# A change to a kernel

A Trainium2 kernel in raw Bass. Each change is traced through the code before it is run; then its result is given, and at the end why.

## The inputs

From the reference program:

~~~python
kernel_name = 'mk_flamingo_gated_d1_seqx_r4_f73c15'
~~~

The reference program's inputs, by name, type and shape:

~~~text
x: float32 [64, 128, 256]
ctx_768: float32 [64, 128, 192]
g_xattn: float32 [1]
g_ffn: float32 [1]
L0_xattn_wq: float32 [256, 256]
L0_xattn_bq: float32 [256]
L0_xattn_wk: float32 [192, 256]
L0_xattn_bk: float32 [256]
L0_xattn_wv: float32 [192, 256]
L0_xattn_bv: float32 [256]
L0_xattn_wo: float32 [256, 256]
L0_xattn_bo: float32 [256]
L0_ffn_router_w: float32 [32, 256]
L0_ffn_router_b: float32 [32]
L0_ffn_weights1: float32 [32, 256, 64]
L0_ffn_bias1: float32 [32, 64]
L0_ffn_weights2: float32 [32, 64, 256]
L0_ffn_bias2: float32 [32, 256]
~~~

## The kernel

This version passes the check below. Parts that the changes do not touch are left out, as marked.

~~~python
import concourse.bass as bass
from concourse import mybir
from concourse.alu_op_type import AluOpType as ALU
from contextlib import ExitStack
F32, F16, BF16 = mybir.dt.float32, mybir.dt.float16, mybir.dt.bfloat16
U32, I32 = mybir.dt.uint32, mybir.dt.int32
ACT = mybir.ActivationFunctionType
X = mybir.AxisListType.X
P = 128
BATCHES, D, DC = 64, 256, 192
HEADS, DH = 16, 16
E, H = 32, 64
# ... lines 13 to 15 left out
TOKENS = BATCHES * P
# ... lines 17 to 20 left out
CH = 4
# ... lines 22 to 27 left out
ROW = D + 4
REGION = TOKENS + 2 * P
PADS = (E // 2) * REGION
ROWS = PADS + P
TILES_PAD = P
TILES = TOKENS // P + E
PACK = 4
NG = 8
NT = 16
PAIRS = TILES // 2
NOBODY = 1 << 20
PADS_AT = 8
SLICE = E // GROUPS
class Group:
    def __init__(self, off):
        self.off = off
        self.par, self.tri = off % 2, off % 3
    def plus(self, d):
        return Group(self.off + d)
    def real(self):
        return 0 <= self.off < GROUPS
    def count(self, per, k=0):
        return self.off * per + k
    def halved(self, per, k=0):
        return (self.off // 2) * per + k
    def thirds(self, per, k=0):
        return (self.off // 3) * per + k
def wait(eng, sem, value):
    if isinstance(value, int) and value <= 0:
        return
    eng.wait_ge(sem, value)
def build(nc, x, ctx_t, g2, wq, bq, wk, bk, wv, bv, wo, bo, rw, rb, w1, b1, w2, b2, out):
    es = ExitStack()
    with es:
        def sb(name, shape, dt=F32):
            return es.enter_context(nc.sbuf_tensor(name, shape, dt))
        def pb(name):
            return es.enter_context(nc.psum_tensor(name, [P, 512], F32))
        def sem(name):
            return es.enter_context(nc.semaphore(name))
        q_image = nc.dram_tensor("q_image", [2, KT, 2, DH, HP, GT], F16, kind="Internal").ap()
        k_image = nc.dram_tensor("k_image", [2, KT, 2, DH, HP, GT], F16, kind="Internal").ap()
        rows = nc.dram_tensor("expert_rows", [ROWS, ROW], F32, kind="Internal").ap()
        ident = sb("ident", [P, P])
        tri = sb("tri", [P, P], BF16)
        ones = sb("ones", [P, P], BF16)
# ... lines 74 to 77 left out
        sign_e = sb("sign_e", [P, E])
        base_e = sb("base_e", [P, E])
        run = sb("run", [P, E])
# ... lines 81 to 98 left out
        pad = sb("pad", [P, ROW])
# ... lines 100 to 136 left out
        lg = sb("lg", [P, GB, E])
# ... lines 138 to 140 left out
        hot = sb("hot", [P, GB, E])
        hots = sb("hots", [P, GB, E], BF16)
        posn = sb("posn", [P, GB, E])
        pos = sb("pos", [P, GB])
        posi = sb("posi", [P, GB], U32)
        ids = sb("ids", [P, GB], I32)
        cnt = sb("cnt", [P, E])
        til = sb("til", [P, E])
        end = sb("end", [P, E])
        zero_e = sb("zero_e", [P, E])
        zero_ids = sb("zero_ids", [P, GB], I32)
        eps_c = sb("eps_c", [P, GB])
        minus = sb("minus", [P, GB])
        group_c = sb("group_c", [P, GB], I32)
        carry_p = sb("carry_p", [P, 8])
        carry_v = sb("carry_v", [P, 4])
        jcol = sb("jcol", [P, 1])
        iota_e = sb("iota_e", [P, E])
# ... lines 159 to 169 stand in the diff
        yr = xn2[:].rearrange("p (a u) n -> p a u n", a=2)
        ido = posn[:].rearrange("p b e -> p (b e)")[:, 0:NG].bitcast(U32)
        yo = [buf[:, 2 * u:2 * u + 2, :] for buf in (xin, xn) for u in range(2)]
        gn = (yin_flat.rearrange("p (a u n) -> p a u n", a=2, u=2),
              xres[:].rearrange("p (a u) n -> p a u n", a=2))
        gx = qs[:].rearrange("p a k t -> p (a k t)").rearrange("p (g a u k t) -> p g a u k t", g=2, a=2, u=2, k=KT)
        hs = ks[:].rearrange("p a k t -> p (a k t)")[:, 0:4 * P].rearrange("p (g u t) -> p g u t", g=2, u=2)
        S = [pb("S0"), pb("S1")]
        ST = [pb("ST0"), pb("ST1")]
        AV = [pb("AV0"), pb("AV1")]
        M = [pb("M0"), pb("M1")]
        names = """consts w_in w_in2 w_in3 bqk_in w_raw8 w_hi w_lo g_in tanh_done bias_in bv_wide bvwo_ready
        gb_a gb_done row_in pool_set av_set b2_w b2_hi b2_lo
        ln1_st ln1_mv ln1_sm xn_done y_hi y_t xt_ready xt_hi xt_lo q_ready q_hi q_lo k_ready k_hi k_lo
        v_ready v_done
        s_ready s_max mt_ready m_done st_ready exp_done av_ready av_out o_ready nrm_r nrm_done at_ready
# ... lines 186 to 192 stand in the diff
        y_in = [sem("y_in0"), sem("y_in1")]
        xr_in = [sem("xr_in0"), sem("xr_in1")]
        ew_in = sem("ew_in")
        q_out = sem("q_out")
        k_out = sem("k_out")
        stk = [sem("stk0"), sem("stk1"), sem("stk2")]
# ... lines 199 to 205 stand in the diff
        Q_AT = {4: 0, 5: 1}
        K_AT = {7: 0, 8: 1}
        ROUTE_AT = 3
        RANKS_AT = 11
        X2_AT = {12: 1, 14: 0}
        block = es.enter_context(nc.Block())
# ... lines 212 to 223 stand in the diff
        def tiles_schedule(fstep, lead):
            def pairs(p):
                def get(d):
                    j = p + d
                    return (j, j % 2, j % (NG // 2), j // (NG // 2)) if 0 <= j < PAIRS else None
                return get
            for p in range(-lead, PAIRS + 3):
                fstep(pairs(p))
        @block.sync
        def _(sp):
            def load_x(a):
                if not a.real():
                    return
                wait(sp, s_["xn_done"], a.count(1))
                sp.dma_start(xin[:, :, :],
                             x[a.count(GB):a.count(GB, GB), :, :].rearrange("b p n -> p b n")).then_inc(x_in[a.par], 16)
# ... lines 240 to 247 left out
            sp.dma_start(bo_b[:, :], bo.partition_broadcast(P)).then_inc(s_["bias_in"], 16)
            sp.dma_start(b2raw[:, 1, :], b1).then_inc(s_["bias_in"], 16)
            sp.dma_start(b2raw[:, 0, :], b2).then_inc(s_["bias_in"], 16)
            sp.dma_start(rw_raw[:, :, :], rw.rearrange("(t p) n -> p t n", p=P)).then_inc(s_["bias_in"], 16)
            sp.dma_start(rb_b[:, :], rb.partition_broadcast(P)).then_inc(s_["bias_in"], 16)
            sp.dma_start(wraw2[:, 2:4, :], wo.rearrange("(t p) n -> p t n", p=P)).then_inc(s_["w_in3"], 16)
            sp.wait_ge(s_["pool_set"], 1)
            sp.dma_start(rows[PADS:PADS + P, :], pad[:, :]).then_inc(pad_out, 16)
            for buf in range(3):
                for t in range(KT):
                    sp.dma_start(kstk[64 * t + STACK:64 * t + STACK + 1, buf, :, :],
                                 ms_row[:].unsqueeze(1).to_broadcast([1, HP, GT])).then_inc(s_["row_in"], 16)
            sp.wait_ge(s_["row_in"], 16 * 6)
            def send_max(n1):
                if n1.real():
                    wait(sp, s_["m_done"], n1.count(1, 1))
# ... lines 264 to 269 stand in the diff
                    load_x(s.plus(4))
                if a.real():
                    for t in range(KT):
                        wait(sp, s_["q_hi"], a.count(2, t + 1))
                        sp.dma_start(q_image[a.par, t, 1].rearrange("d j n -> j d n"), qs[:, 0, t, :]
                                     ).then_inc(q_out, 16)
                    for t in range(KT):
                        wait(sp, s_["q_lo"], a.count(2, t + 1))
                        sp.dma_start(q_image[a.par, t, 0].rearrange("d j n -> j d n"), qs[:, 1, t, :]
                                     ).then_inc(q_out, 16)
                    for t in range(KT):
                        wait(sp, s_["k_hi"], a.count(2, t + 1))
                        sp.dma_start(k_image[a.par, t, 0].rearrange("d j n -> j d n"), ks[:, 0, t, :]
                                     ).then_inc(k_out, 16)
                    for t in range(KT):
                        wait(sp, s_["k_lo"], a.count(2, t + 1))
# ... lines 286 to 291 left out
                    sp.dma_start(w2r[:, :], w2[:, p.count(SLICE * D):p.count(SLICE * D, SLICE * D)]).then_inc(ew_in, 16)
                send_max(n1)
                if a.real():
                    def stack(dst, src, first):
                        for t in range(KT):
                            rows_of = 64 * t
                            sp.dma_start(dst[rows_of:rows_of + DH], src[t, first]).then_inc(stk[a.tri], 16)
                            sp.dma_start(dst[rows_of + DH:rows_of + 3 * DH], src[t].rearrange("a d j n -> (a d) j n")
                                         ).then_inc(stk[a.tri], 16)
                    if g.real():
                        wait(sp, s_["st_ready"], g.count(CHUNKS, CHUNKS))
                    wait(sp, q_out, a.count(64, 64))
                    stack(qstk[:, a.tri, :, :], q_image[a.par], 1)
                    wait(sp, k_out, a.count(64, 64))
                    stack(kstk[:, a.tri, :, :], k_image[a.par], 0)
                if n1.real():
# ... lines 308 to 323 stand in the diff
                    for t in range(m, m + NG // 2):
# ... lines 325 to 335 stand in the diff
        @block.gpsimd
        def _(pool):
            g_ = nc.gpsimd
            def carry(site):
                return g_.tensor_tensor(carry_p[:, site:site + 1], zero_e[:, 0:1], zero_e[:, 0:1], ALU.add)
            g_.memset(ident[:], 0.0)
            g_.memset(tri[:], 1.0)
            g_.memset(ones[:], 1.0)
            g_.memset(ones16[:], 1.0)
            g_.memset(half[:], -0.5)
            g_.memset(zero_e[:], 0.0)
            g_.memset(eps_c[:], EPS)
            g_.memset(minus[:], -1.0)
            g_.memset(group_c[:], GT)
            g_.memset(zero_ids[:], 0)
            g_.memset(hots[:], 0.0)
            g_.iota(rank_e[:], pattern=[[-1, E]], base=E, channel_multiplier=0, allow_small_or_imprecise_dtypes=True)
            g_.iota(iota_e[:], pattern=[[1, E]], base=0, channel_multiplier=0, allow_small_or_imprecise_dtypes=True)
            g_.iota(jcol[:], pattern=[[0, 1]], base=0, channel_multiplier=1, allow_small_or_imprecise_dtypes=True)
            g_.iota(ids[:], pattern=[[P, GB]], base=-GT, channel_multiplier=1)
            g_.iota(base_e[:].rearrange("p (i o) -> p i o", o=2), pattern=[[REGION, E // 2], [REGION - 1, 2]],
                    base=0, channel_multiplier=0, allow_small_or_imprecise_dtypes=True)
            g_.iota(sign_e[:].rearrange("p (i o) -> p i o", o=2), pattern=[[0, E // 2], [-2, 2]],
                    base=1, channel_multiplier=0, allow_small_or_imprecise_dtypes=True)
            g_.memset(ms_row[:], MS)
            for n in range(PACK):
                g_.memset(places[:, :, n:n + 1], float(E ** n))
            g_.memset(v[:], 1.0)
            g_.memset(x2[:, :, :, D + 3:D + 4], 0.0)
            g_.memset(pad[:], 0.0).then_inc(s_["consts"], 1)
            pool.wait_ge(s_["consts"], 1)
            g_.memset(pad[:, D + 2:D + 3].bitcast(U32), NOBODY)
            g_.tensor_copy(run[:], base_e[:])
            g_.affine_select(out=tri[:], in_=tri[:], compare_op=ALU.is_gt, fill=0.0, base=0,
                             pattern=[[1, P]], channel_multiplier=-1)
            g_.affine_select(out=ident[:], in_=ident[:], compare_op=ALU.not_equal, fill=1.0, base=0,
                             pattern=[[1, P]], channel_multiplier=-1).then_inc(s_["pool_set"], 1)
            pool.wait_ge(s_["pool_set"], 1)
            def norm_scale(mv, st, ve, rs, nm, shift, k0):
                link = s_[st]
                g_.tensor_tensor(ve, mv[:, :, 1], eps_c[:], ALU.add).then_inc(link, 1)
# ... lines 377 to 379 left out
                g_.tensor_tensor(nm, mv[:, :, 0], rs, ALU.mult).then_inc(link, 1)
                wait(pool, link, k0(3))
                g_.tensor_tensor(shift, nm, minus[:], ALU.mult).then_inc(link, 1)
                wait(pool, link, k0(4))
            def step(s):
                nxt, a, n1, g, f, r = s.plus(4), s.plus(3), s.plus(1), s, s.plus(-1), s.plus(-2)
                if a.real():
# ... lines 387 to 390 left out
                    g_.tensor_tensor(ys[:, 0, :], yin[:, 0, :], zeros, ALU.add).then_inc(s_["y_t"], 1)
                    g_.tensor_tensor(ys[:, 2, :], yin[:, 1, :], zeros, ALU.add).then_inc(s_["y_t"], 1)
                    wait(pool, s_["y_t"], a.count(2, 2))
                    g_.tensor_tensor(ys[:, 1, :], yin[:, 0, :], ys[:, 0, :], ALU.subtract).then_inc(s_["y_hi"], 1)
# ... lines 395 to 398 left out
                    g_.tensor_tensor(ys[H:P, 2, :], yin[H:P, 1, :], ys[H:P, 2, :], ALU.subtract).then_inc(s_["y_hi"], 2)
                    wait(pool, s_["y_hi"], a.count(3, 3))
                if n1.real():
                    wait(pool, s_["ew_hi"], n1.count(2, 2))
                    o1, c1 = n1.count(SLICE * KT * P), SLICE * KT * P
                    g_.tensor_tensor(w1s[:, 1, o1:o1 + c1].rearrange("p (c u n) -> p c u n", u=2, n=H),
                                     w1r[:].rearrange("p (c n) -> p c n", n=H).unsqueeze(2).to_broadcast([P, SLICE * KT, 2, H]),
                                     w1s[:, 0, o1:o1 + c1].rearrange("p (c u n) -> p c u n", u=2, n=H),
                                     ALU.subtract).then_inc(s_["ew_lo"], 1)
                    o2, c2 = n1.count(SLICE * D), SLICE * D
                    g_.tensor_tensor(w2s[:, 1, o2:o2 + c2], w2r[:], w2s[:, 0, o2:o2 + c2],
                                     ALU.subtract).then_inc(s_["ew_lo"], 1)
                if f.real():
                    wait(pool, s_["ln2_mv"], f.count(GB, GB))
                    wait(pool, s_["ids_done"], f.count(2))
                    g_.tensor_tensor(ids[:], ids[:], group_c[:], ALU.add).then_inc(s_["ids_done"], 1)
                    norm_scale(mv2, "ln2_sm", ve2[:], x2[:, f.par, :, D], nm2[:], x2[:, f.par, :, D + 1], lambda k: f.count(4, k))
                    wait(pool, s_["ids_done"], f.count(2, 1))
                    g_.tensor_tensor(x2[:, f.par, :, D + 2].bitcast(I32), ids[:], zero_ids[:], ALU.add).then_inc(s_["ids_done"], 1)
                    wait(pool, s_["x2t_ready"], f.count(2))
                    carry(4 + s.par)
                    for b in range(GB):
                        last = g_.tensor_scalar(xn2[:, b, :], x2[:, f.par, b, 0:D], x2[:, f.par, b, D:D + 1],
                                                x2[:, f.par, b, D + 1:D + 2], ALU.mult, ALU.add)
                    last.then_inc(s_["xn2_done"], 1)
                if g.real():
                    wait(pool, xr_in[g.par], g.halved(16, 16))
                    if g.off == 0:
                        pool.wait_ge(s_["gb_done"], 1)
                    g_.tensor_tensor(xres[:, :, :], xres[:, :, :],
# ... lines 429 to 434 stand in the diff
                                              in_=x2[:, r.par, b, :], in_offset=None).then_inc(scat[r.par], 16)
                if nxt.real():
                    wait(pool, s_["ln1_mv"], nxt.count(GB, GB))
                    norm_scale(mv1, "ln1_sm", ve1[:], rs1[:], nm1[:], ve1[:], lambda k: nxt.count(4, k))
                    wait(pool, s_["xt_ready"], nxt.count(2))
                    carry(s.par)
                    for b in range(GB):
                        last = g_.tensor_scalar(xn[:, b, :], xin[:, b, :], rs1[:, b:b + 1], ve1[:, b:b + 1],
                                                ALU.mult, ALU.add)
                    last.then_inc(s_["xn_done"], 1)
            schedule(step)
            def two_tiles(n, lap):
                wait(pool, s_["f_carry"], lap * (NG // 2) + (n // 2 + 1))
                wait(pool, s_["f_out"], lap * (NG // 2) + (n // 2 + 1))
                carry(6).then_inc(s_["f_carry"], 1)
                for m in (n, n + 1):
                    g_.indirect_dma_start(out=out, out_offset=bass.IndirectOffsetOnAxis(ap=ido[:, m:m + 1], axis=0),
# ... lines 452 to 454 left out
            for lap in range(TILES // NG):
                for n in range(0, NG, 2):
                    two_tiles(n, lap)
        @block.scalar
        def _(act):
# ... lines 460 to 507 left out
            def max_row(n1):
# ... lines 509 to 512 left out
                a_.activation(mrow[:, :], M[1][0:HEADS, :], ACT.Copy, scale=-1.0 / MS).then_inc(s_["m_done"], 1)
# ... lines 514 to 523 left out
            def xt_hi(a, t):
                act.wait_ge(s_["xt_ready"], a.count(2, t + 1))
                wait(act, s_["y_ready"], a.count(2, -6))
                a_.copy(xt[:, 0, t, :], M[t][:]).then_inc(s_["xt_hi"], 1)
            def q_hi(a, t):
                act.wait_ge(s_["q_ready"], a.count(2, t + 1))
                wait(act, q_out, a.count(64))
                a_.activation(qs[:, 0, t, :], M[t][:], ACT.Identity, bias=bqk8[:, 0, t:t + 1]).then_inc(s_["q_hi"], 1)
            def k_hi(a, t):
                act.wait_ge(s_["k_ready"], a.count(2, t + 1))
                wait(act, k_out, a.count(64))
                a_.activation(ks[:, 0, t, :], M[t][:], ACT.Identity, bias=bqk8[:, 1, t:t + 1]).then_inc(s_["k_hi"], 1)
            def x2_whole(a, f, n, t):
# ... lines 537 to 540 left out
                a_.copy(x2t[:, 0, t, :], M[t][:]).then_inc(s_["x2t_hi"], 1)
            def step(s):
# ... lines 543 to 563 left out
                    if f.real():
                        act.wait_ge(s_["lg_ready"], f.count(1, 1))
                    for t in range(KT):
                        act.wait_ge(s_["at_ready"], g.count(2, t + 1))
                        a_.copy(at[:, 0, t, :], S[t][:]).then_inc(s_["at_hi"], 1)
                if a.real():
                    for t in range(2):
                        act.wait_ge(s_["v_ready"], a.count(2, t + 1))
                        wait(act, s_["av_ready"], a.count(CHUNKS, -2 * CHUNKS))
                        heads = 2 * HEADS * VW
                        vv = v[:, a.tri, t * heads:t * heads + heads].rearrange("p (h d) -> p h d", d=VW)[:, :, 0:DH]
                        a_.activation(vv, ST[t][:].rearrange("p (h d) -> p h d", d=DH), ACT.Copy,
                                      scale=1.0 / WS).then_inc(s_["v_done"], 1)
                if s.off == -3:
                    late_weights()
                if p.real():
# ... lines 580 to 589 stand in the diff
                wait(act, s_["f_t"], j + (-3))
                a_.activation(gn[j // 2 % 2][:, i, 1, :], gt[lap % 2][:, 2 * m + 1, 0:D], ACT.Identity,
                              bias=gt[lap % 2][:, 2 * m + 1, D + 1:D + 2], scale=gt[lap % 2][:, 2 * m + 1, D:D + 1]
                              ).then_inc(s_["f_norm1"], 1)
            def moved_hi(p):
                j, i, m, lap = p
                act.wait_ge(s_["f_t"], j + 1)
                wait(act, s_["f_h"], j + (-1))
                a_.copy(gx[:, i, 0, :, :, :], S[i][:].rearrange("p (u k t) -> p u k t", u=2, k=KT)).then_inc(s_["f_hi"], 1)
            def hidden_hi(p):
                j, i, m, lap = p
                act.wait_ge(s_["f_h"], j + 1)
                wait(act, s_["f_y"], j + (-1))
                a_.activation(hs[:, i, :, :], ST[i][:, 0:2 * P].rearrange("p (u t) -> p u t", u=2), ACT.Relu
                              ).then_inc(s_["f_hs"], 1)
            def relu_out(p):
                j, i, m, lap = p
                act.wait_ge(s_["f_y"], j + 1)
                wait(act, s_["f_out"], j + (-1))
# ... lines 609 to 617 left out
        def _(dve):
# ... lines 619 to 623 left out
            def early_weights():
                dve.wait_ge(s_["w_hi"], 2)
                v_.tensor_tensor(wq_s[:, 1, :, :], wraw[:, 0:2, :], wq_s[:, 0, :, :], ALU.subtract).then_inc(s_["w_lo"], 1)
                v_.tensor_tensor(wk_s[:, 1, :, :], wraw[:, 2:4, :], wk_s[:, 0, :, :], ALU.subtract).then_inc(s_["w_lo"], 1)
                dve.wait_ge(s_["w_hi"], 4)
                v_.tensor_tensor(wv_s[:, 1, :, :], wraw2[:, 0:2, :], wv_s[:, 0, :, :], ALU.subtract).then_inc(s_["w_lo"], 1)
                dve.wait_ge(s_["pool_set"], 1)
            def late_weights():
                dve.wait_ge(s_["b2_hi"], 2)
                for n in (E, 3 * E):
                    v_.tensor_tensor(b2hl[n:n + E, :, :], b2raw[n:n + E, :, :], b2hl[n:n + E, :, :], ALU.subtract).then_inc(s_["b2_lo"], 1)
                v_.tensor_tensor(etmp[:, 0:2, :], ident[:, 0:2 * E].rearrange("p (a e) -> p a e", e=E),
                                 ident[:, 2 * E:4 * E].rearrange("p (a e) -> p a e", e=E), ALU.add).then_inc(s_["b2_lo"], 1)
                dve.wait_ge(s_["b2_lo"], 3)
                v_.tensor_tensor(pick16[:], etmp[:, 0, :], etmp[:, 1, :], ALU.add).then_inc(s_["b2_lo"], 1)
                v_.tensor_tensor(rw_s[:, 1, :, :], rw_raw[:], rw_s[:, 0, :, :], ALU.subtract).then_inc(s_["w_lo"], 1)
                dve.wait_ge(s_["bvwo_ready"], 1)
                v_.tensor_tensor(gbias[:], AV[0][:, 0:D], bo_b[:], ALU.add).then_inc(s_["gb_a"], 1)
                dve.wait_ge(s_["gb_a"], 1)
                dve.wait_ge(s_["tanh_done"], 1)
                v_.tensor_scalar(gbias[:], gbias[:], tg[:, 0:1], None, ALU.mult).then_inc(s_["gb_done"], 1)
                dve.wait_ge(s_["w_hi"], 7)
                v_.tensor_tensor(wo_s[:, 1, :, :], wraw2[:, 2:4, :], wo_s[:, 0, :, :], ALU.subtract).then_inc(s_["w_lo"], 1)
# ... lines 647 to 666 left out
            def rank_post(r, n):
                link = s_["rk_link"]
                if n == 0:
                    dve.wait_ge(s_["rk_ready"], r.count(1, 1))
                    v_.tensor_tensor(posn[:], M[0][:, 0:GB * E].rearrange("p (b e) -> p b e", b=GB),
                                     run[:].unsqueeze(1).to_broadcast([P, GB, E]), ALU.add).then_inc(link, 1)
                    dve.wait_ge(link, r.count(3, 1))
                    v_.tensor_tensor(run[:], M[0][:, GB * E:GB * E + E], run[:], ALU.add).then_inc(s_["rk_read"], 1)
                    v_.tensor_tensor(posn[:], posn[:], hot[:], ALU.mult).then_inc(link, 1)
# ... lines 676 to 685 left out
            def lo_part(dst, src, hi, ready, n, done, bias=None):
                dve.wait_ge(s_[ready], n)
                if bias is None:
                    v_.tensor_tensor(dst, src, hi, ALU.subtract).then_inc(s_[done], 1)
                else:
                    v_.scalar_tensor_tensor(out=dst, in0=src, scalar=bias, in1=hi, op0=ALU.add,
                                            op1=ALU.subtract).then_inc(s_[done], 1)
            def logits(f):
                dve.wait_ge(s_["lg_ready"], f.count(1, 1))
                v_.scalar_tensor_tensor(out=lg[:], in0=M[0][:, 0:GB * E].rearrange("p (b e) -> p b e", b=GB), scalar=1.0 / WS,
                                        in1=rb_b[:].unsqueeze(1).to_broadcast([P, GB, E]), op0=ALU.mult, op1=ALU.add
                                        ).then_inc(s_["lg_done"], 1)
            def route(r, n):
                link = s_["route"]
                ranks_e = rank_e[:].unsqueeze(1).to_broadcast([P, GB, E])
                if n == 0:
                    dve.wait_ge(s_["lg_done"], r.count(1, 1))
                    v_.reduce_max(lmax[:], lg[:], X).then_inc(link, 1)
                if n == 1:
                    dve.wait_ge(link, r.count(5, 1))
                    v_.tensor_tensor(pick[:], lg[:], lmax[:].unsqueeze(2).to_broadcast([P, GB, E]), ALU.is_ge).then_inc(link, 1)
                if n == 2:
                    dve.wait_ge(link, r.count(5, 2))
                    v_.tensor_tensor(pick[:], pick[:], ranks_e, ALU.mult).then_inc(link, 1)
# ... lines 710 to 712 left out
                if n == 4:
                    dve.wait_ge(link, r.count(5, 4))
                    v_.tensor_tensor(hot[:], ranks_e, first[:].unsqueeze(2).to_broadcast([P, GB, E]),
                                     ALU.is_equal).then_inc(link, 1)
                if n == 5:
                    dve.wait_ge(link, r.count(5, 5))
                    v_.tensor_tensor(hots[:], hot[:], sign_e[:].unsqueeze(1).to_broadcast([P, GB, E]), ALU.mult
                                     ).then_inc(s_["hot_done"], 1)
            def step(s):
                nxt, a, n1, g, f, r = s.plus(4), s.plus(3), s.plus(1), s, s.plus(-1), s.plus(-2)
                for c in range(CHUNKS):
# ... lines 724 to 732 left out
                    if a.real() and c - 1 in XN_AT:
                        t = XN_AT[c - 1]
                        lo_part(xt[:, 1, t, :], M[t][:], xt[:, 0, t, :], "xt_hi", a.count(2, t + 1), "xt_lo")
                    if a.real() and c - 1 in Q_AT:
                        t = Q_AT[c - 1]
                        lo_part(qs[:, 1, t, :], M[t][:], qs[:, 0, t, :], "q_hi", a.count(2, t + 1), "q_lo", bqk8[:, 0, t:t + 1])
                    if a.real() and c - 1 in K_AT:
                        t = K_AT[c - 1]
                        lo_part(ks[:, 1, t, :], M[t][:], ks[:, 0, t, :], "k_hi", a.count(2, t + 1), "k_lo", bqk8[:, 1, t:t + 1])
# ... lines 742 to 745 left out
                    if f.real() and c - 1 in X2_AT:
                        t = X2_AT[c - 1]
                        lo_part(x2t[:, 1, t, :], M[t][:], x2t[:, 0, t, :], "x2t_hi", f.count(2, 2 - t), "x2t_lo")
                if nxt.real() and n1.real():
                    next_stats(nxt)
                if s.off == -4:
                    next_stats(nxt)
                    early_weights()
                if s.off == -3:
                    late_weights()
                if g.real():
                    banks = [bank[:].rearrange("p (h d) -> p h d", d=32) for bank in (S[0], S[1], AV[0], AV[1])]
                    for part in ((0, 1, 2), (3,)):
# ... lines 759 to 761 left out
                        for b in part:
                            dve.wait_ge(s_["nrm_r"], g.count(4, b + 1))
                            v_.tensor_tensor(an[:, b, :].rearrange("p (h d) -> p h d", d=DH), banks[b][:, :, 0:DH],
                                             rec[:, b, :].unsqueeze(2).to_broadcast([P, HEADS, DH]), ALU.mult
# ... lines 766 to 771 left out
                if g.real():
# ... lines 773 to 776 left out
                    for t in range(2):
                        dve.wait_ge(s_["y_ready"], g.count(2, t + 1))
                        v_.scalar_tensor_tensor(out=x2[:, g.par, 2 * t:2 * t + 2, 0:D],
                                                in0=M[t][:].rearrange("p (b n) -> p b n", b=2), scalar=1.0 / WS,
                                                in1=xres[:, 2 * t:2 * t + 2, :], op0=ALU.mult, op1=ALU.add
                                                ).then_inc(s_["x2_done"], 1)
                if g.real():
                    dve.wait_ge(s_["x2_done"], g.count(2, 2))
            schedule(step)
            link, n = s_["t_link"], [0]
            def then(ins):
                n[0] += 1
                ins.then_inc(link, 1)
                dve.wait_ge(link, n[0])
            def floored(dst, src, add):
                then(v_.tensor_scalar(dst, src, float(add), 1.0 / P, ALU.add, ALU.mult))
# ... lines 793 to 804 stand in the diff
            then(v_.reduce_sum(eidx[:, 0:1], ecmp[:], X))
            then(v_.tensor_scalar(ehot[:], iota_e[:], eidx[:, 0:1], None, ALU.is_equal))
            then(v_.tensor_tensor(etmp[:, 3, :], end[:], til[:], ALU.subtract))
            then(v_.tensor_tensor(etmp[:, 0, :], etmp[:, 3, :], ehot[:], ALU.mult))
            then(v_.tensor_scalar(etmp[:, 3, :], sign_e[:], -1.0, (P - 1) / 2.0, ALU.add, ALU.mult))
# ... lines 810 to 818 stand in the diff
            v_.tensor_scalar(eidx[:, 0:1], eidx[:, 0:1], float(E - 1), None, ALU.min).then_inc(s_["t_cols"], 1)
            dve.wait_ge(s_["t_tr"], 1)
            then(v_.tensor_copy(trow[:, 1, :], M[0][0:1, P:2 * P]))
            packed = pick[0:1].rearrange("p b e -> p (b e)").rearrange("p (w n) -> p w n", n=PACK)
            then(v_.tensor_tensor(packed, M[0][0:1, 0:P].rearrange("p (w n) -> p w n", n=PACK), places[:], ALU.mult))
            then(v_.reduce_sum(ecmp[0:1, 0:TILES_PAD // PACK], packed, X))
            v_.tensor_copy(trow[:, 0, 0:TILES_PAD // PACK], ecmp[0:1, 0:TILES_PAD // PACK]).then_inc(s_["t_rows"], 1)
            def normed(p):
                j, i, m, lap = p
                dve.wait_ge(t_in[2 * j % NT], 2 * j // NT * 16 + 16)
                wait(dve, s_["f_t"], j + (-3))
                v_.tensor_scalar(gn[j // 2 % 2][:, i, 0, :], gt[lap % 2][:, 2 * m, 0:D], gt[lap % 2][:, 2 * m, D:D + 1],
                                 gt[lap % 2][:, 2 * m, D + 1:D + 2], ALU.mult, ALU.add).then_inc(s_["f_norm"], 1)
            def moved_lo(p):
                j, i, m, lap = p
                dve.wait_ge(s_["f_hi"], j + 1)
                v_.tensor_tensor(gx[:, i, 1, :, :, :], S[i][:].rearrange("p (u k t) -> p u k t", u=2, k=KT),
                                 gx[:, i, 0, :, :, :], ALU.subtract).then_inc(s_["f_lo"], 1)
            def hidden_lo(p):
                j, i, m, lap = p
                dve.wait_ge(s_["f_hs"], j + 1)
                v_.scalar_tensor_tensor(out=hs[H:P, i, :, :], in0=ST[i][H:P, 0:2 * P].rearrange("p (u t) -> p u t", u=2),
                                        scalar=0.0, in1=hs[H:P, i, :, :], op0=ALU.max, op1=ALU.subtract
                                        ).then_inc(s_["f_hlo"], 1)
            def finish(p):
                j, i, m, lap = p
                dve.wait_ge(s_["f_yr"], j + 1)
                for u in range(2):
                    wait(dve, t_out[2 * m + u], lap * 16)
                v_.scalar_tensor_tensor(out=yo[m], in0=yr[:, i, :, :], scalar=tg[:, 1:2], in1=gt[lap % 2][:, 2 * m:2 * m + 2, 0:D],
                                        op0=ALU.mult, op1=ALU.add)
                v_.tensor_copy(ido[:, 2 * m:2 * m + 2], gt[lap % 2][:, 2 * m:2 * m + 2, D + 2].bitcast(U32)).then_inc(s_["f_out"], 1)
            def fstep(at_):
                for d, stage in ((0, moved_lo), (-1, hidden_lo), (2, normed), (-3, finish)):
                    p = at_(d)
                    if p is not None:
                        stage(p)
            tiles_schedule(fstep, lead=2)
        @block.tensor
        def _(pe):
            t_ = nc.tensor
            pe.wait_ge(s_["pool_set"], 1)
            pe.wait_ge(s_["w_lo"], 3)
            def late_weights():
                pe.wait_ge(s_["av_set"], 1)
                pe.wait_ge(s_["bv_wide"], 1)
                pe.wait_ge(s_["w_in3"], 16)
                for t in range(KT):
                    last = t_.matmul(AV[0][:, 0:D], bvb[:, t, :], wraw2[:, 2 + t, :], start=(t == 0), stop=(t == KT - 1))
                last.then_inc(s_["bvwo_ready"], 1)
            def scores_wait(n1, c):
# ... lines 870 to 881 left out
            def score_pairs(n1, g, c):
# ... lines 883 to 889 left out
                for i in range(CH):
                    cols = slice(i * P, (i + 1) * P)
                    if n1.real():
                        row, hp = 64 * (cs // 2), CH * (cs % 2) + i
                        last = t_.matmul(S[(c + 1) % 2][:, cols], qstk[row:row + STACK, n1.tri, hp, tok],
                                         kstk[row:row + STACK, n1.tri, hp, tok], start=True, stop=True)
                        if i == CH - 1:
                            last.then_inc(s_["s_ready"], 1)
                    if g.real():
                        row, hp = 64 * (ct // 2), CH * (ct % 2) + i
                        last = t_.matmul(ST[c % 2][:, cols], kstk[row:row + STACK + 1, g.tri, hp, tok],
                                         qstk[row:row + STACK + 1, g.tri, hp, tok], start=True, stop=True)
                        if i == CH - 1:
                            last.then_inc(s_["st_ready"], 1)
            def times_v(g, c):
# ... lines 905 to 911 left out
                for i in range(CH):
                    h = (b * HEADS + CH * cc + i) * VW
                    last = t_.matmul(AV[b % 2][32 * i:32 * i + VW, cc * P:(cc + 1) * P], v[:, g.tri, h:h + VW],
                                     pt[:, c % NPT, i * P:(i + 1) * P], start=True, stop=True)
                last.then_inc(s_["av_ready"], 1)
            def max_t(n1, a, f):
# ... lines 918 to 922 left out
                for b in range(GB):
                    last = t_.transpose(M[1][0:HEADS, b * P:(b + 1) * P], mx[:, b, :], ident[:])
                last.then_inc(s_["mt_ready"], 1)
            def normed_t(a, n1, f, t):
                if t == 0:
                    pe.wait_ge(s_["xn_done"], a.count(1, 1))
                wait(pe, s_["k_lo"], a.count(2, t - 1) if a.off > 0 else 0)
# ... lines 930 to 933 left out
                for b in range(GB):
                    last = t_.transpose(M[t][:, b * P:(b + 1) * P], xn[:, b, t * P:(t + 1) * P], ident[:])
                last.then_inc(s_["xt_ready"], 1)
            def queries(a, m):
                pe.wait_ge(s_["xt_lo"], a.count(2, 2))
                split_matmul(M[m][:], [(wq_s[:, i, t, m * P:(m + 1) * P], xt[:, j, t, :])
                                       for t in range(KT) for i, j in THREE]).then_inc(s_["q_ready"], 1)
            def keys(a, m):
# ... lines 942 to 945 left out
                split_matmul(M[m][:], [(wk_s[:, i, t, col], ys[:, j, :]) for i, t, j in
                                       ((0, 0, 0), (1, 0, 0), (0, 0, 1), (0, 1, 2), (1, 1, 2))]
                             ).then_inc(s_["k_ready"], 1)
            def x2_t(a, f, r, t):
# ... lines 950 to 957 left out
                for b in range(GB):
                    last = t_.transpose(M[t][:, b * P:(b + 1) * P], xn2[:, b, t * P:(t + 1) * P], ident[:])
                last.then_inc(s_["x2t_ready"], 1)
            def ranks(r, a):
# ... lines 962 to 966 left out
                t_.matmul(M[0][:, 0:GB * E], tri[:], oh, start=True, stop=False)
                for b in range(1, GB):
                    last_b = b == GB - 1
                    t_.matmul(M[0][:, b * E:GB * E], ones[:], oh[:, 0:(GB - b) * E], start=False, stop=last_b)
                for b in range(GB):
                    last = t_.matmul(M[0][:, GB * E:GB * E + E], ones[:], oh[:, b * E:(b + 1) * E],
# ... lines 973 to 976 left out
            def split_matmul(bank, pairs):
                for n, (w, m) in enumerate(pairs):
                    last = t_.matmul(bank, w, m, start=(n == 0), stop=(n == len(pairs) - 1))
                return last
            THREE = ((0, 0), (1, 0), (0, 1))
            def step(s):
# ... lines 983 to 998 left out
                def heads_back(b):
                    pe.wait_ge(s_["av_out"], g.count(4, b + 1))
                    bank = (S[0], S[1], AV[0], AV[1])[b]
                    for cc in range(4):
                        last = t_.transpose(bank[:, cc * P:(cc + 1) * P], ot[:, b, cc * P:(cc + 1) * P], ident[:])
# ... lines 1004 to 1018 left out
                if s.off == -2:
# ... lines 1020 to 1032 left out
                if f.real():
                    pe.wait_ge(s_["x2t_lo"], f.count(2, 2))
                    for b in range(GB):
                        tok = slice(b * P, (b + 1) * P)
                        last = split_matmul(M[0][:, b * E:(b + 1) * E],
                                            [(x2t[:, i, t, tok], rw_s[:, j, t, :]) for t in range(KT) for i, j in THREE])
                    last.then_inc(s_["lg_ready"], 1)
                if g.real():
                    pe.wait_ge(s_["nrm_done"], g.count(4, 4))
                    for t in range(KT):
                        for b in range(GB):
                            last = t_.transpose(S[t][:, b * P:(b + 1) * P], an[:, b, t * P:(t + 1) * P], ident[:])
# ... lines 1045 to 1047 left out
                if s.off == -3:
                    late_weights()
                if g.real():
# ... lines 1051 to 1053 left out
                        pe.wait_ge(s_["k_lo"], a.count(2, 2))
                    if n1.real():
                        pe.wait_ge(s_["m_done"], n1.count(1, 1))
                    for t in range(KT):
                        pe.wait_ge(s_["at_lo"], g.count(2, t + 1))
                        for b in range(GB):
                            tok = slice(b * P, (b + 1) * P)
                            for n, (i, j) in enumerate(THREE):
                                last = t_.matmul(M[b // 2][:, (b % 2) * D:(b % 2) * D + D], at[:, i, t, tok], wo_s[:, j, t, :],
                                                 start=(t == 0 and n == 0 and b % 2 == 0),
                                                 stop=(t == KT - 1 and n == 2 and b % 2 == 1))
                            if t == KT - 1 and b % 2:
                                last.then_inc(s_["y_ready"], 1)
            schedule(step)
            pe.wait_ge(s_["t_cols"], 1)
            for n in range(2):
                last = t_.transpose(M[0][0:1, n * P:(n + 1) * P], eidx[:, n:n + 1], ident[:])
            last.then_inc(s_["t_tr"], 1)
            pe.wait_ge(s_["t_rows"], 1)
# ... lines 1073 to 1079 stand in the diff
                    one[t] = pe.snap((words[t // PACK] >> (5 * (t % PACK))) & (E - 1))
                    held[t] = pe.snap(one[t] * D)
            def moved(p):
                j, i, m, lap = p
                pe.wait_ge(s_["f_norm"], j + 1)
                wait(pe, s_["f_lo"], j + (-1))
                for u in range(2):
                    if u:
                        pe.wait_ge(s_["f_norm1"], j + 1)
                    for k in range(KT):
                        col = u * D + k * P
                        last = t_.transpose(S[i][:, col:col + P], gn[j // 2 % 2][:, i, u, k * P:(k + 1) * P], ident[:])
                last.then_inc(s_["f_t"], 1)
            def hidden(p):
                j, i, m, lap = p
                pe.wait_ge(s_["f_lo"], j + 1)
                wait(pe, s_["f_hlo"], j + (-1))
                for u in range(2):
                    e = held[2 * j + u]
                    bank = ST[i][:, u * P:(u + 1) * P]
                    t_.matmul(bank, b2hl[:, 1, 0:P], pick16[:, bass.ds(one[2 * j + u], 1)].to_broadcast([P, P]), start=True, stop=False)
                    for n in range(KT * 3):
                        k, (w, x_) = n // 3, THREE[n % 3]
                        last = t_.matmul(bank, w1s[:, w, bass.ds(e + k * P, P)], gx[:, i, x_, u, k, :],
                                         start=False, stop=(n == KT * 3 - 1))
                last.then_inc(s_["f_h"], 1)
            def output(p):
                j, i, m, lap = p
                pe.wait_ge(s_["f_hlo"], j + 1)
                wait(pe, s_["f_yr"], j + (-1))
                for u in range(2):
                    cols = bass.ds(held[2 * j + u], D)
                    bank = AV[i][:, u * D:(u + 1) * D]
                    t_.matmul(bank, pick16[:, bass.ds(one[2 * j + u], 1)].to_broadcast([P, P]), b2hl[:, 0, :], start=True, stop=False)
                    t_.matmul(bank, hs[:, i, u, :], w2s[:, 0, cols], start=False, stop=False)
                    last = t_.matmul(bank, hs[:, i, u, :], w2s[:, 1, cols], start=False, stop=True)
                last.then_inc(s_["f_y"], 1)
# ... lines 1117 to 1125 stand in the diff
                    hidden(p1)
                if p2 is not None:
                    output(p2)
            tiles_schedule(fstep, lead=0)
def kernel(x, ctx_768, g_xattn, g_ffn, L0_xattn_wq, L0_xattn_bq, L0_xattn_wk, L0_xattn_bk, L0_xattn_wv, L0_xattn_bv,
           L0_xattn_wo, L0_xattn_bo, L0_ffn_router_w, L0_ffn_router_b, L0_ffn_weights1, L0_ffn_bias1,
           L0_ffn_weights2, L0_ffn_bias2):
    import numpy as np
    import concourse.bacc as bacc
    from concourse.bass_utils import run_bass_kernel_spmd
    def arr(a):
        return np.ascontiguousarray(np.asarray(a))
    def tail_twice(a):
        a = np.asarray(a)
        return np.ascontiguousarray(np.concatenate([a, a[P:DC]], axis=0))
    def twice(a):
# ... lines 1142 to 1169 left out
~~~

## The check

Each version is built for the chip and then run in the instruction-level simulator with its race detector on. The run must end, and the outputs must be finite and agree with the reference within bounds. A version can fail by a data race, a semaphore race, a deadlock, NaN or inf, wrong values, a read of memory that it has not written, or a refusal by the build. The simulator fills memory that was never written with NaN and refuses most reads of bytes that still belong to an earlier tile.

## Change 1, to the kernel above

~~~diff
--- before.py
+++ after.py
@@ -159,11 +159,10 @@
         ecmp = sb("ecmp", [P, E])
         eidx = sb("eidx", [P, 2])
         ehot = sb("ehot", [P, E])
-        etmp = sb("etmp", [P, 4, E])
-        ered = sb("ered", [P, 4])
+        etmp = sb("etmp", [P, 5, E])
+        ered = sb("ered", [P, 5])
         places = sb("places", [1, TILES_PAD // PACK, PACK])
         trow = w1r[0:1, 0:2 * P].bitcast(U32).rearrange("p (a b) -> p a b", a=2)
-        prow = sb("prow", [1, E], U32)
         yin_flat = yin[:].rearrange("p a n -> p (a n)")
         gt = (x2[:].rearrange("p a b n -> p (a b) n"),
               v[:].rearrange("p a n -> p (a n)")[:, 0:NG * ROW].rearrange("p (b n) -> p b n", b=NG))
@@ -186,7 +185,7 @@
         at_hi at_lo xb_done y_ready x2_done ln2_st ln2_mv ln2_sm xn2_done x2t_ready x2t_hi x2t_lo
         lg_ready lg_done route hot_done rk_ready rk_read rk_link pos_done ids_done
         ew_r8 ew_hi ew_lo
-        t_link p_rows t_cols t_tr t_rows
+        t_link t_cols t_tr t_rows
         f_norm f_norm1 f_t f_hi f_lo f_h f_hs f_hlo f_y f_yr f_out f_carry""".split()
         s_ = {n: sem(n) for n in names}
         x_in = [sem("x_in0"), sem("x_in1")]
@@ -199,7 +198,7 @@
         m_in = [sem("m_in0"), sem("m_in1")]
         scat = [sem("scat0"), sem("scat1")]
         pad_out = sem("pad_out")
-        pads_done = [sem(f"pads_done{n}") for n in range(E // PADS_AT)]
+        pads_done = sem("pads_done")
         t_in = [sem(f"t_in{n}") for n in range(NT)]
         t_out = [sem(f"t_out{n}") for n in range(NG)]
         XN_AT = {0: 0, 1: 1}
@@ -212,12 +211,6 @@
         def schedule(step):
             for n in range(-4, GROUPS + 2):
                 step(Group(n))
-        def pad_rows(eng, k):
-            for e in range(PADS_AT * k, PADS_AT * k + PADS_AT, PADS_AT // 2):
-                ends = nc.values_load_multi_w_load_instructions(prow[0:1, e:e + PADS_AT // 2], engines=[eng.engine],
-                                                                min_val=0, max_val=PADS)[1]
-                for r in ends:
-                    eng.dma_start(rows[bass.ds(r, P), :], pad[:, :]).then_inc(pads_done[k], 16)
         def load_row(eng, row, first, n, top):
             return nc.values_load_multi_w_load_instructions(trow[0:1, row, bass.ds(first, n)], engines=[eng.engine],
                                                             min_val=0, max_val=top)[1]
@@ -264,6 +257,10 @@
                     for half in range(2):
                         sp.dma_start(qstk[64 * half + STACK:64 * half + STACK + 1, n1.tri, :, :],
                                      mrow[HP * half:HP * half + HP, :]).then_inc(m_in[n1.par], 16)
+            def first_rows(k):
+                for e in range(PADS_AT * k, PADS_AT * k + PADS_AT):
+                    row = (e // 2) * REGION + (REGION - P) * (e % 2)
+                    sp.dma_start(rows[row:row + P, :], pad[:, :]).then_inc(pads_done, 16)
             def step(s):
                 a, p, n1, g = s.plus(3), s.plus(2), s.plus(1), s
                 if s.off > -4:
@@ -308,16 +305,13 @@
                     wait(sp, s_["x2_done"], n1.count(2))
                     sp.dma_start(xres[:, :, :],
                                  x[n1.count(GB):n1.count(GB, GB), :, :].rearrange("b p n -> p b n")).then_inc(xr_in[n1.par], 16)
+                if -2 <= s.off < E // PADS_AT - 2:
+                    first_rows(s.off + 2)
             schedule(step)
-            def pads_landed(k):
-                sp.wait_ge(pads_done[k], 16 * PADS_AT)
-            sp.wait_ge(s_["p_rows"], 1)
+            sp.wait_ge(s_["t_rows"], 1)
             sp.wait_ge(pad_out, 16)
-            pad_rows(sp, 0)
-            sp.wait_ge(s_["t_rows"], 1)
             wait(sp, scat[0], 16 * GB * GROUPS // 2)
             wait(sp, scat[1], 16 * GB * GROUPS // 2)
-            pads_landed(0)
             def tiles_of(k):
                 for m in range(k * NG, k * NG + NG, NG // 2):
                     first = load_row(sp, 1, m, NG // 2, PADS)
@@ -325,11 +319,7 @@
                         wait(sp, s_["f_out"], t // 2 + 1 - NT // 2)
                         sp.dma_start(gt[t % NT // NG][:, t % NG, :], rows[bass.ds(first[t - m], P), :]
                                      ).then_inc(t_in[t % NT], 16)
-            tiles_of(0)
-            pad_rows(sp, 3)
-            for k in range(1, TILES // NG):
-                if k < E // PADS_AT:
-                    pads_landed(k)
+            for k in range(TILES // NG):
                 tiles_of(k)
             for n in range(NG):
                 wait(sp, t_out[n], 16 * TILES // NG)
@@ -429,6 +419,8 @@
                                      gbias[:].unsqueeze(1).to_broadcast([P, GB, D]), ALU.add).then_inc(s_["xb_done"], 1)
                 if r.real():
                     wait(pool, s_["pos_done"], r.count(1, 1))
+                    if r.off == 0:
+                        pool.wait_ge(pads_done, 16 * E)
                     carry(2 + s.par)
                     for b in range(GB):
                         g_.indirect_dma_start(out=rows[:, :], out_offset=bass.IndirectOffsetOnAxis(ap=posi[:, b:b + 1], axis=0),
@@ -580,10 +572,6 @@
                     expert_raw(p)
                     expert_hi(p)
             schedule(step)
-            act.wait_ge(s_["p_rows"], 1)
-            act.wait_ge(pad_out, 16)
-            pad_rows(act, 1)
-            pad_rows(act, 2)
             def normed(p):
                 j, i, m, lap = p
                 act.wait_ge(t_in[(2 * j + 1) % NT], (2 * j + 1) // NT * 16 + 16)
@@ -793,12 +781,9 @@
                 then(v_.tensor_scalar(dst, dst, -0.498, 8388608.0, ALU.add, ALU.add))
                 then(v_.tensor_scalar(dst, dst, 8388608.0, 1.0, ALU.subtract, ALU.max))
             dve.wait_ge(s_["rk_read"], GROUPS)
-            then(v_.tensor_scalar(etmp[:, 0, :], sign_e[:], -1.0, (P - 1) / 2.0, ALU.add, ALU.mult))
-            then(v_.tensor_tensor(etmp[:, 1, :], etmp[:, 0, :], run[:], ALU.add))
-            v_.tensor_copy(prow[:], etmp[0:1, 1, :]).then_inc(s_["p_rows"], 1)
-            dve.wait_ge(s_["p_rows"], 1)
             then(v_.tensor_tensor(cnt[:], run[:], base_e[:], ALU.subtract))
             then(v_.tensor_tensor(cnt[:], cnt[:], sign_e[:], ALU.mult))
+            v_.tensor_scalar(etmp[:, 4, :], cnt[:], float(P), 0.0, ALU.subtract, ALU.max)
             floored(til[:], cnt[:], P - 1)
             then(v_.tensor_tensor_scan(end[:], til[:], zero_e[:], 0.0, ALU.add, ALU.add))
             then(v_.tensor_scalar(ecmp[:], end[:], jcol[:, 0:1], None, ALU.is_le))
@@ -810,9 +795,11 @@
             then(v_.tensor_tensor(etmp[:, 3, :], etmp[:, 3, :], base_e[:], ALU.add))
             then(v_.tensor_tensor(etmp[:, 1, :], etmp[:, 3, :], ehot[:], ALU.mult))
             then(v_.tensor_tensor(etmp[:, 2, :], sign_e[:], ehot[:], ALU.mult))
+            then(v_.tensor_tensor(etmp[:, 4, :], etmp[:, 4, :], ehot[:], ALU.mult))
             then(v_.tensor_copy(etmp[:, 3, :], ehot[:]))
             then(v_.reduce_sum(ered[:], etmp[:], X))
             then(v_.tensor_scalar(eidx[:, 1:2], jcol[:], ered[:, 0:1], float(P), ALU.subtract, ALU.mult))
+            then(v_.tensor_scalar(eidx[:, 1:2], eidx[:, 1:2], ered[:, 4:5], None, ALU.min))
             then(v_.tensor_scalar(eidx[:, 1:2], eidx[:, 1:2], ered[:, 2:3], ered[:, 1:2], ALU.mult, ALU.add))
             then(v_.tensor_scalar(ered[:, 3:4], ered[:, 3:4], -float(PADS), float(PADS), ALU.mult, ALU.add))
             then(v_.tensor_tensor(eidx[:, 1:2], eidx[:, 1:2], ered[:, 3:4], ALU.add))
@@ -1073,7 +1060,8 @@
             pe.wait_ge(s_["ew_lo"], 2 * GROUPS)
             pe.wait_ge(s_["ew_hi"], 2 * GROUPS)
             pe.wait_ge(s_["b2_lo"], 4)
-            words, held, one = {}, {}, {}
+            held, one = {}, {}
+            words = load_row(pe, 0, 0, TILES // PACK, E ** PACK - 1)
             def experts(j):
                 for u in range(2):
                     t = 2 * j + u
@@ -1117,9 +1105,6 @@
             def fstep(at_):
                 p0, p1, p2 = at_(0), at_(-1), at_(-2)
                 if p0 is not None:
-                    if p0[0] % 4 == 0:
-                        for n, word in enumerate(load_row(pe, 0, p0[0] // 2, 2, E ** PACK - 1)):
-                            words[p0[0] // 2 + n] = word
                     moved(p0)
                     experts(p0[0])
                 if p1 is not None:
~~~

### Trace

1. Hunks in order.
- `etmp` grows to [P,5,E] and `ered` to [P,5]; `prow` goes.
- Semaphore `p_rows` goes; `pads_done` changes from four semaphores to one.
- `pad_rows`, which wrote pads at register-held rows, goes.
- SP gains `first_rows(k)`: eight static DMAs from `pad` into `rows`, called at the end of steps -2 to 1.
- The SP tail drops the `p_rows` wait, its pad writes and `pads_landed`, and runs all laps plainly.
- Pool waits `pads_done` >= 16*E before the first scatter.
- ACT drops its `p_rows` and `pad_out` waits and its pad writes.
- DVE drops the `prow` computation and adds plane 4 of `etmp`, its masking, and a `min` on `eidx[:, 1:2]`.
- PE loads 24 words at once instead of two every fourth pair.

2. Layout. `base_e` is i*REGION for an even expert and i*REGION+REGION-1 for an odd one; `sign_e` is +1 and -1. REGION = 8192+256 = 8448. `first_rows` gives e=0 row 0, e=1 row 8320, e=2 row 8448, e=31 row 15*8448+8320 = 135040, ending at 135168 = PADS. An even run fills 0, 1, 2 and up; an odd one fills 8447 and down. These are the first 128 rows of each. Could a large even run enter its neighbour's pads? At most 8192 tokens reach row 8191, below 8320, and the odd run's lowest row is 256, above 127. The regions stay apart.

3. Tile starts, by hand. For cnt=300, til=3, plane 4 holds max(300-128,0)=172. Local tiles 0, 1, 2 give 0, 128, 256, and the `min` gives 0, 128, 172. Even: base+172 covers rows 172 to 299, all real. Odd: plane 3 is base-127, so -172 gives base-299 to base-172, also all real. For cnt=50, the cap is 0 and the tile reads 50 real rows and 78 pads. For cnt=0, `floored` still gives til=1, and the tile reads 128 pads. Unused tiles have `ehot` all zero: `ered` columns 4, 2 and 1 are 0, so the result is 0+PADS, the spare pad tile. No unwritten row is read.

4. DVE hazards. The new `v_.tensor_scalar(etmp[:, 4, :], cnt[:], ...)` has no increment. Is its result visible when `etmp[:, 4, :]*ehot` reads it? The Trainium skill, in its VectorE page, warns that DRAIN does not make a same-engine read-after-write safe, and that a semaphore or one intervening DVE op removes the staleness. Here `floored`, the scan and several more `then(...)` instructions follow, each with a waited increment, and the ScalarE/VectorE queues are strict FIFO. The read is well behind. Its own input `cnt` is closed by the preceding `then`, and nothing rewrites `cnt`.

5. The masking, copy, `reduce_sum` and `min` all go through `then`. `reduce_sum(ered[:], etmp[:], X)` maps [P,5,E] to [P,5]. `ered[:, 4:5]` is a [P,1] fp32 scalar, as `ered[:, 2:3]` is. Values stay at or below 135168 in magnitude, exact under 2^24.

6. `pad` before its DMAs. Pool sets zeros, then NOBODY in column D+2, then raises `pool_set` on a later Pool instruction. SP has `sp.wait_ge(s_["pool_set"], 1)` before `schedule(step)`, so step -2 is covered. The old tail also read `pad`, so its bytes are not reused before then.

7. Pads against scatters. Pool's first scatter is at r.off=0, Pool step 2. It waits 16*32=512. SP issues 8 DMAs in each of steps -2, -1, 0, 1: 32*16=512. This total requires every DMA to finish, so sharing one semaphore lets no partial count pass. Later scatters follow that wait on Pool.

8. Could that wait deadlock? SP must finish step 1. Pool step 2 already waits `xr_in[g.par]` for g=2 before the scatter block, and that load is issued by SP in step 1 just above `first_rows(3)`. The new wait asks for nothing blocked behind anything new: after the `xres` DMA the eight pad DMAs have no wait. Some SP wait lines are left out, but all of them precede a load Pool already needed.

9. Tail reads. SP no longer waits for the pads itself. Does something order them before `tiles_of`? Pads reach 512, then Pool issues scatters, then `scat` reaches full count, then SP reads. `wait(sp, scat[0], 16 * GB * GROUPS // 2)` and its twin carry this transitively; PADS rows have `pad_out`.

10. Waits removed with blocks. ACT lost `p_rows`, but its first tail instruction waits `t_in`, raised by SP loads after `t_rows`, later in DVE's program than `p_rows` was. `gn`, `gx`, `hs` reuse therefore remains behind the attention phase. SP lost `p_rows` too, replaced by the later `t_rows`. The remaining printed uses of `prow` and `pad_rows` are all deleted.

11. PE words. `load_row(pe, 0, 0, TILES // PACK, ...)` reads words 0 to 23; DVE wrote 0 to 31 before `t_rows`, which PE waits on. Tile 95 uses word 23, present. Is holding 24 values plus the live `one` and `held` too much for the register file? Six `held` and `one` pairs at most are live, so some 36 values. The Trainium skill does not give a register count; this remains an open build risk.

12. Overlapping output rows. With cnt=300, tiles 1 and 2 both contain rows 172 to 255, so two indirect DMAs write the same rows of `out`. `two_tiles` issues m and m+1 with no wait between. Are the bytes equal? Tokens are independent through the expert matmuls, and both tiles use the same expert, weights and operation order. However, tile parity decides whether DVE (`u=0`) or ACT (`u=1`) normalises, as multiply-add; a last-bit difference is possible but well inside bounds. Either writer's value is right.

13. Would the detector object? The passing kernel has many indirect writes to `out`, whose pattern is the whole tensor, in flight together, and register-addressed pad writes beside unordered scatters into `rows`. So it does not treat such DMAs as covering the whole tensor. Whether it resolves individual rows is not shown; if it does, the duplicated rows are an unordered write pair.

14. Space. `etmp` adds 128 bytes and `ered` 4, while `prow` returned 128; growth is 4 bytes. Semaphores fall by four.

15. Weighing. Layout, cap, counts and ordering all close. The riskiest new access is the duplicated write to `out`; the shared expert and equal inputs make its value harmless, with row-level race detection the main remaining danger, then PE registers at build. The forecast is a pass, with a data race as the leading alternative.

Verdict before the run: it passes the check (chance of passing: 73 in 100).

### Result

The version failed with a data race.

~~~text
RaceCondition: Single-core race (core 0)
WRITE(out) without proper synchronization with prior op WRITE(out) that updates t_out1 to 16, but this WRITE only waited on t_out1 >= 0. Both are SDMA packets (numbered per (queue, engine) ring, over the whole run, in the order their producers registered them): prior is packet #65 on SWDGE queue 0 (qPoolDynamic) engine 7; current is packet #66 on SWDGE queue 0 (qPoolDynamic) engine 0: different SDMA engines of one queue, and nothing but a waited semaphore orders packets across engines. Remedy: wait the earlier DMA's semaphore before issuing the later one, or keep every packet of one destinatio [cut]
Prior Instruction I-3254 :  PL DMACopy out=[dt.float32@out_set:[[256, 8192], [1, 256]]] in=[dt.float32@xin_set+256:[[1024, 128], [1, 256]], dt.uint32@posn_set+1:[[128, 128], [1, 1]], R[Pool_val_8191_3252]] queue=qPoolDynamic mode=Copy oob_is_err=False cce_op=AluOpType.bypass single_packet=False ant_dge_precooked=False  update:S[t_out1]+=16
Current Instruction I-3260 :  PL DMACopy out=[dt.float32@out_set:[[256, 8192], [1, 256]]] in=[dt.float32@xin_set+512:[[1024, 128], [1, 256]], dt.uint32@posn_set+2:[[128, 128], [1, 1]], R[Pool_val_8191_3258]] queue=qPoolDynamic mode=Copy oob_is_err=False cce_op=AluOpType.bypass single_packet=False ant_dge_precooked=False  update:S[t_out2]+=16
~~~

## Trying a fix

Steps 12 and 13 found this: I-3254 (`t_out1`, packet #65, engine 7) and I-3260 (`t_out2`, packet #66, engine 0) write shared rows of `out` unordered. The new `min` brings it. Each scatter must await its predecessor, across pairs and laps too. The remedy text is cut.

~~~diff
--- before.py
+++ after.py
@@ -441,4 +441,5 @@
                 carry(6).then_inc(s_["f_carry"], 1)
                 for m in (n, n + 1):
+                    wait(pool, t_out[m - 1], 16 * (lap + (m > 0)))
                     g_.indirect_dma_start(out=out, out_offset=bass.IndirectOffsetOnAxis(ap=ido[:, m:m + 1], axis=0),
                                           in_=yo[m // 2][:, m % 2, :], in_offset=None, bounds_check=TOKENS - 1, oob_is_err=False
~~~

Only the last two tiles of an expert overlap, and they are consecutive, so the full count on the previous tile's semaphore orders them. For m = 0 the index -1 names `t_out[7]`, due 16 * lap. That DMA is already issued and needs nothing later, so no deadlock follows. The next increment of that semaphore comes after the wait on Pool. A left-out line or a later hidden fault is the remaining risk. Chance of passing: 88 in 100.

The patched version passed the check.

The pass confirms that ordering successive scatters to `out` ends the reported race; the patched version was not run on a chip. Only tiles that share rows need the order, but the routing decides at run time which neighbours share rows, so the fixed program waits before every scatter that has a predecessor. The wait gives up all overlap between successive output scatters, while the static pads and the cap stay. The line that raises `t_out[m]` is left out of the listing, but the message shows the scatters updating `t_out1` and `t_out2` by 16.

## Why change 1 failed

Two DMAs that write the same bytes need an order between them, such as a wait on the earlier one's completion semaphore. The message says so for packets on different engines, and the DMA page of the Trainium skill agrees. Before the change, tile starts stayed 128 apart within a run and tail slots held `NOBODY`, so each valid row of `out` had one writer and needed no such wait. With the new `min`, the last tile of an expert with more than 128 tokens starts at `cnt - 128` and, unless `cnt` is a multiple of 128, repeats tokens of the tile before it.

On a chip both writers carry the same token through the same expert weights. Even a mixed row should differ only by rounding, so likely only the checker objects (not run).

The trace in hindsight. Step 12 went wrong, and step 15 repeated the error by calling the duplicated write harmless and by saying that the ordering closes. Step 12 found the double write, then closed it with "Either writer's value is right", although the check fails an unordered pair whatever its values. It also looked for the pair inside one `two_tiles` call. Calls take m = 0, 1 and then 2, 3, so the reported tiles fall in different calls, and a wait placed only inside a call would have missed them.

Step 13 was right that the check does not treat these DMAs as covering the whole tensor, but it left open whether rows are resolved. The passing code pointed towards row resolution: its scatters to `out` are in flight together without a shared valid row, and a whole-tensor check would have refused them. With that reading, the shared rows that step 12 named give the race. The register doubt in step 11 did not materialise: the failing version was built and ran as far as the race, and the patched version ran to the end.

To carry over. When tiles are made to overlap so that the tail needs no padding, list every scatter that the shared rows reach, and require one writer per row or the earlier DMA's completion before the later one is issued, here by a wait on its semaphore. Equal values do not order two writes.
